# A change to a kernel

A Trainium2 kernel in raw Bass. Each change is traced through the code before it is run; then its result is given, and at the end why.

## The inputs

From the reference program:

~~~python
kernel_name = 'mk_dlrm_tower_d1_rec_r8_e66ad3'
~~~

The reference program's inputs, by name, type and shape:

~~~text
r_dense_features: float32 [2048, 128]
ids: int32 [2048, 26]
tbl_0: float32 [12500, 128]
tbl_1: float32 [1250, 128]
tbl_2: float32 [1250, 128]
tbl_3: float32 [1250, 128]
tbl_4: float32 [1000, 128]
tbl_5: float32 [1000, 128]
tbl_6: float32 [1250, 128]
tbl_7: float32 [12500, 128]
tbl_8: float32 [12500, 128]
tbl_9: float32 [125000, 128]
tbl_10: float32 [12500, 128]
tbl_11: float32 [1000, 128]
tbl_12: float32 [1250, 128]
tbl_13: float32 [1000, 128]
tbl_14: float32 [12500, 128]
tbl_15: float32 [12500, 128]
tbl_16: float32 [1000, 128]
tbl_17: float32 [1250, 128]
tbl_18: float32 [1000, 128]
tbl_19: float32 [12500, 128]
tbl_20: float32 [1000, 128]
tbl_21: float32 [1250, 128]
tbl_22: float32 [1000, 128]
tbl_23: float32 [1000, 128]
tbl_24: float32 [12500, 128]
tbl_25: float32 [1250, 128]
W_top1: float32 [607, 512]
b_top1: float32 [512]
W_top2: float32 [512, 256]
b_top2: float32 [256]
W_top3: float32 [256, 1]
~~~

## The kernel

This version passes the check below.

~~~python
from contextlib import ExitStack
import concourse.bass as bass
from concourse import mybir
F32 = mybir.dt.float32
I32 = mybir.dt.int32
U32 = mybir.dt.uint32
F32R = mybir.dt.float32r
ALU = mybir.AluOpType
ACT = mybir.ActivationFunctionType
B, D, F = 2048, 128, 26
C = F + 1
T = 128
PAIR = 2 * T
NP = B // PAIR
N1, N2 = 512, 256
QUAD = 4
GS = T // 4
BLK = 4 * C
BLKC = 4 * F
GB = 4
NG = GS // GB
HALF = C // 2
RPC = 9
KP = RPC * HALF
NCH = C * HALF // KP
M1, M2 = N1 // 128, N2 // 128
SEL = 7
VS = 1000
VC = -(-VS // 128)
VR = VS - 128 * (VC - 1)
STAGES = BLKC * GS // (VC * D)
RING = 3
EARLY = 2
NGATHER = F - SEL
QUADS = [range(k, min(k + QUAD, NGATHER)) for k in range(0, NGATHER, QUAD)]
NQ = len(QUADS)
HIGH = -(1 << 12)
def feature_order(sizes):
    last = [n for n in range(F) if sizes[n] == VS][-SEL:]
    return [n for n in range(F) if n not in last] + last
def pair_rows():
    rows = [C * p + k for p in range(C - 1) for k in range(HALF)]
    return rows + list(range(HALF, 2 * HALF))
PIECES = ((slice(0, 128), slice(0, VC - 1)), (slice(0, VR), slice(VC - 1, VC)))
def selections(q, first, second):
    n, early = NQ, 0 if first else EARLY if second else 1
    if not (first or second):
        q, n = q - 1, n - 1
        if q < 0:
            return range(0)
    return range(early + q * (SEL - early) // n, early + (q + 1) * (SEL - early) // n)
def program(nc, x_t, ids, ids_t, tables, w_dense, w_pairs, b1, w2, b2, w3, out):
    ctx = ExitStack()
    with ctx:
        def sb(name, shape, dt=F32):
            return ctx.enter_context(nc.sbuf_tensor(name, shape, dt))
        def ps(name):
            return ctx.enter_context(nc.psum_tensor(name, [128, 512], F32))
        def sem(name):
            return ctx.enter_context(nc.semaphore(name))
        square = nc.dram_tensor("square", (C * F, PAIR), F32, kind="Internal").ap()
        ident = sb("ident", [128, 128])
        index = [sb(f"index{a}", [T, F], I32) for a in range(2)]
        rows = [sb(f"rows{a}", [T, NGATHER, D]) for a in range(2)]
        feats = [sb(f"feats{a}", [D, GS, 4, C]) for a in range(2)]
        prods = [sb(f"prods{a}", [128, BLKC, GS]) for a in range(2)]
        piece = [prods[n].rearrange("p c g -> p (c g)")[:, k * VC * D:(k + 1) * VC * D]
                 .rearrange("p (c d) -> p c d", c=VC) for n in range(2) for k in range(STAGES)]
        masked = piece[-1]
        pairs = sb("pairs", [KP, NCH, PAIR])
        ids_all = sb("ids_all", [128, SEL, PAIR], I32)
        row_of = sb("row_of", [128, VC], I32)
        onehot = [sb(f"onehot{k}", [128, VC, PAIR], F32R) for k in range(RING)]
        high = [sb(f"high{k}", [128, VC, D], F32R) for k in range(SEL)]
        low = [sb(f"low{k}", [128, VC, D], F32R) for k in range(SEL)]
        dense = sb("dense", [D, B])
        h1 = sb("h1", [128, M1, PAIR])
        h2 = sb("h2", [128, M2, PAIR])
        wdense = sb("wdense", [D, 2, N1])
        wpairs = sb("wpairs", [KP, NCH, N1])
        w2s = sb("w2s", [128, M1, N2])
        w3s = sb("w3s", [128, M2])
        b1s = sb("b1s", [128, M1])
        b2s = sb("b2s", [128, M2])
        y = sb("y", [T, B // T])
        p_turn = [ps(f"p_turn{k}") for k in range(2)]
        p_gram = [ps(f"p_gram{k}") for k in range(2)]
        p_sel = [ps(f"p_sel{k}") for k in range(2)]
        p_mlp = ps("p_mlp")
        p_rows = ps("p_rows")
        def bank1(m, tail):
            return (p_turn + p_sel)[m] if tail else p_mlp
        def bank2(m, tail):
            return p_gram[m] if tail else p_mlp
        s_zero = sem("s_zero")
        s_ident = sem("s_ident")
        s_row_of = sem("s_row_of")
        s_rows_kept = sem("s_rows_kept")
        s_dense = sem("s_dense")
        s_weights = sem("s_weights")
        s_wdense = sem("s_wdense")
        s_table = [sem(f"s_table{k}") for k in range(SEL)]
        s_masked = sem("s_masked")
        s_high = sem("s_high")
        s_low = sem("s_low")
        s_index = [sem(f"s_index{a}") for a in range(2)]
        s_rows = [[sem(f"s_rows{a}_{q}") for q in range(NQ)] for a in range(2)]
        s_turned = sem("s_turned")
        s_feats = sem("s_feats")
        s_fdense = sem("s_fdense")
        s_ids_all = sem("s_ids_all")
        s_onehot = sem("s_onehot")
        s_sel = sem("s_sel")
        s_fsel = sem("s_fsel")
        s_gram = sem("s_gram")
        s_prods = sem("s_prods")
        s_stored = [sem(f"s_stored{a}") for a in range(2)]
        s_pairs = sem("s_pairs")
        s_last = [sem(f"s_last{c}") for c in range(NCH)]
        s_h1 = sem("s_h1")
        s_h1r = sem("s_h1r")
        s_h2 = sem("s_h2")
        s_h2r = sem("s_h2r")
        s_y = sem("s_y")
        s_yr = sem("s_yr")
        s_out = sem("s_out")
        s_passed = sem("s_passed")
        block = ctx.enter_context(nc.Block())
        @block.sync
        def _(sp):
            def load_index(i, a):
                sp.dma_start(index[a][:, :], ids[bass.ds((2 * i + a) * T, T), :]).then_inc(s_index[a], 16)
            def load_ids_all(i):
                src = ids_t[:, bass.ds(i * PAIR, PAIR)]
                src = src.rearrange("(o k) s -> o k s", o=1).to_broadcast([128, SEL, PAIR])
                sp.dma_start(ids_all[:, :, :], src).then_inc(s_ids_all, 16)
            def load_weights():
                sp.dma_start(wdense[:, :, :], w_dense.rearrange("a d n -> d a n")).then_inc(s_weights, 16)
                sp.dma_start(wpairs[:, :, :], w_pairs.rearrange("c p n -> p c n")).then_inc(s_weights, 16)
                sp.dma_start(w2s[:, :, :], w2.rearrange("(k p) n -> p k n", p=128)).then_inc(s_weights, 16)
                sp.dma_start(w3s[:, :], w3).then_inc(s_weights, 16)
                sp.dma_start(b1s[:, :], b1).then_inc(s_weights, 16)
                sp.dma_start(b2s[:, :], b2).then_inc(s_weights, 16)
            for a in range(2):
                load_index(0, a)
            for k in range(SEL):
                t = tables[F - 1 - k]
                whole = 128 * (VC - 1)
                raw = piece[k % STAGES]
                if k >= STAGES:
                    sp.wait_ge(s_low, 2 * (k - STAGES + 1))
                sp.dma_start(raw[:, 0:VC - 1, :], t[0:whole, :].rearrange("(c p) d -> p c d", p=128))\
                  .then_inc(s_table[k], 16)
                sp.dma_start(raw[0:VR, VC - 1, :], t[whole:VS, :]).then_inc(s_table[k], 16)
                if k == 0:
                    load_ids_all(0)
                if k == 1:
                    sp.dma_start(dense[:, 0:PAIR], x_t[:, 0:PAIR]).then_inc(s_dense, 16)
            def store(i, a, first=False):
                sp.wait_ge(s_prods, (2 * i + a + 1) * NG)
                sp.sem_inc(s_passed, 1)
                if a == 0 and not first:
                    sp.wait_ge(s_pairs, 64 * i)
                for j in range(4):
                    dst = square.rearrange("(f g) s -> f g s", g=F)
                    lo = a * T + j * GS
                    sp.dma_start(dst[:, :, lo:lo + GS], prods[a][C * j:C * j + C, F * j:F * j + F, :])\
                      .then_inc(s_stored[a], 16)
            def read_back(i, tiles, first=False):
                for a in tiles:
                    sp.wait_ge(s_stored[a], 64 * i + 64)
                    sp.sem_inc(s_passed, 1)
                if not first:
                    sp.wait_ge(s_h1, M1 * i)
                at, n = tiles[0] * T, len(tiles) * T
                for c in range(NCH):
                    done = s_last[c] if tiles == (1,) else s_pairs
                    k = min(RPC, C - 1 - c * RPC)
                    src = bass.AP(square.tensor, C * RPC * c * PAIR + at,
                                  [[C * PAIR, k], [PAIR, HALF], [1, n]])
                    sp.dma_start(pairs[0:k * HALF, c, at:at + n], src).then_inc(done, 16)
                src = bass.AP(square.tensor, HALF * PAIR + at, [[PAIR, HALF], [1, n]])
                sp.dma_start(pairs[KP - HALF:KP, NCH - 1, at:at + n], src).then_inc(done, 16)
            def pair(i, first=False, second=False, last=False):
                if not first:
                    store(i - 1, 1, first=second)
                    read_back(i - 1, (0, 1), first=second)
                if not last:
                    sp.wait_ge(s_onehot, SEL * (i + 1))
                    sp.sem_inc(s_passed, 1)
                    load_ids_all(i + 1)
                    sp.wait_ge(s_turned, NQ * (2 * i + 1))
                    sp.sem_inc(s_passed, 1)
                    load_index(i + 1, 0)
                if first:
                    sp.dma_start(dense[:, PAIR:B], x_t[:, PAIR:B]).then_inc(s_dense, 16)
                store(i, 0, first=first)
                if not last:
                    sp.wait_ge(s_turned, NQ * (2 * i + 2))
                    sp.sem_inc(s_passed, 1)
                    load_index(i + 1, 1)
                if first:
                    load_weights()
                if last:
                    read_back(i, (0,))
            pair(0, first=True)
            pair(1, second=True)
            with sp.Fori(2, NP - 1) as i:
                pair(i)
            pair(NP - 1, last=True)
            store(NP - 1, 1)
            read_back(NP - 1, (1,))
            sp.wait_ge(s_yr, NP + 1)
            sp.dma_start(out, y[:, :]).then_inc(s_out, 16)
            sp.wait_ge(s_out, 16)
        @block.gpsimd
        def _(pool):
            def pair(i, first=False):
                for a in range(2):
                    pool.wait_ge(s_index[a], 16 * (i + 1))
                    pool.sem_inc(s_passed, 1)
                    for q, quad in enumerate(QUADS):
                        if not first:
                            pool.wait_ge(s_turned, NQ * (2 * i - 2 + a) + q + 1)
                            pool.sem_inc(s_passed, 1)
                        for f in quad:
                            pool.indirect_dma_start(
                                out=rows[a][:, f, :], out_offset=None, in_=tables[f],
                                in_offset=bass.IndirectOffsetOnAxis(
                                    ap=index[a][:, f:f + 1].bitcast(U32), axis=0),
                            ).then_inc(s_rows[a][q], 16)
            pool.iota(row_of[:, :], pattern=[[128, VC]], base=0, channel_multiplier=1).then_inc(s_row_of, 1)
            pool.wait_ge(s_zero, 1)
            pool.affine_select(out=ident[:, :], in_=ident[:, :], compare_op=ALU.not_equal, fill=1.0,
                               base=0, pattern=[[-1, 128]], channel_multiplier=1).then_inc(s_ident, 1)
            pair(0, first=True)
            pair(1)
            with pool.Fori(2, NP) as i:
                pair(i)
        @block.tensor
        def _(pe):
            def turn(i, a, q, first=False):
                n = NQ * (2 * i + a) + q
                quad = QUADS[q]
                pe.wait_ge(s_rows[a][q], 16 * len(quad) * (i + 1))
                if not (first and a == 0 and q < 2):
                    pe.wait_ge(s_feats, n - 1)
                for k, f in enumerate(quad):
                    mm = pe.transpose(p_turn[(NQ * a + q) % 2][:, k * T:k * T + T], rows[a][:, f, :],
                                      ident[:, :])
                mm.then_inc(s_turned, 1)
            def select(i, k, first=False, second=False):
                n = SEL * i + k
                pe.wait_ge(s_onehot, n + 1)
                if first or second:
                    pe.wait_ge(s_high, 2 * (k + 1))
                    pe.wait_ge(s_low, 2 * (k + 1))
                if not (first and k < 2):
                    pe.wait_ge(s_fsel, n - 1 if SEL % 2 == 0 or k > 0 else n)
                for c in range(VC):
                    r = 128 if c < VC - 1 else VR
                    hot = onehot[k % RING][0:r, c, :]
                    for part in (high, low):
                        mm = pe.matmul(p_sel[k % 2][:, 0:PAIR], part[k][0:r, c, :], hot,
                                       start=(c == 0 and part is high),
                                       stop=(c == VC - 1 and part is low))
                mm.then_inc(s_sel, 1)
            def gram(i, a, banks):
                t = 2 * i + a
                if banks[0] == 0:
                    pe.wait_ge(s_feats, NQ * (t + 1))
                    pe.wait_ge(s_fsel, SEL * (i + 1))
                    pe.wait_ge(s_fdense, t + 1)
                for b in banks:
                    n = NG * t + b
                    if not (isinstance(n, int) and n < 2):
                        pe.wait_ge(s_prods, n - 1)
                    for k in range(GB):
                        group = feats[a][:, GB * b + k, :, :].rearrange("d j f -> d (j f)")
                        mm = pe.matmul(p_gram[b % 2][0:BLK, BLKC * k:BLKC * k + BLKC], group,
                                       feats[a][:, GB * b + k, :, 1:C], start=True, stop=True)
                    mm.then_inc(s_gram, 1)
            def layer1(i, m, first=False):
                if m >= 1:
                    pe.wait_ge(s_h1r, M1 * i + m)
                elif not first:
                    pe.wait_ge(s_yr, i)
                cols = slice(128 * m, 128 * m + 128)
                pe.matmul(bank1(m, False)[:, 0:PAIR], wdense[:, 0, cols], dense[:, bass.ds(i * PAIR, PAIR)],
                          start=True, stop=False)
                if m == 0:
                    pe.wait_ge(s_pairs, 64 * (i + 1))
                for c in range(NCH):
                    mm = pe.matmul(bank1(m, False)[:, 0:PAIR], wpairs[:, c, cols], pairs[:, c, :],
                                   start=False, stop=(c == NCH - 1))
                mm.then_inc(s_h1, 1)
            def layer1_dense(tile):
                for m in range(M1):
                    pe.matmul(bank1(m, True)[:, 0:T], wdense[:, 0, 128 * m:128 * m + 128],
                              dense[:, tile * T:tile * T + T], start=True, stop=False)
            def layer1_pairs(own, last=False):
                for c in range(NCH):
                    if last:
                        pe.wait_ge(s_last[c], 32 if c == NCH - 1 else 16)
                    elif c == 0:
                        pe.wait_ge(s_pairs, 64 * NP)
                    for m in range(M1):
                        mm = pe.matmul(bank1(m, True)[:, 0:T], wpairs[:, c, 128 * m:128 * m + 128],
                                       pairs[:, c, own], start=False, stop=(c == NCH - 1))
                        if c == NCH - 1:
                            mm.then_inc(s_h1, 1)
            def layer2(u, own, blocks=range(M2), tail=False):
                if not tail:
                    pe.wait_ge(s_h1r, M1 * (u + 1))
                for m in blocks:
                    if not tail and m >= 1:
                        pe.wait_ge(s_h2r, M2 * u + m)
                    for k in range(M1):
                        if tail and m == 0:
                            pe.wait_ge(s_h1r, M1 * u + k + 1)
                        mm = pe.matmul(bank2(m, tail)[:, 0:own.stop - own.start],
                                       w2s[:, k, 128 * m:128 * m + 128], h1[:, k, own],
                                       start=(k == 0), stop=(k == M1 - 1))
                    mm.then_inc(s_h2, 1)
            def layer3(u, own):
                for a in range(own.start // T, own.stop // T):
                    for k in range(M2):
                        if a == own.start // T and (k == 0 or own.stop - own.start == T):
                            pe.wait_ge(s_h2r, M2 * u + (k + 1 if own.stop - own.start == T else M2))
                        mm = pe.matmul(p_mlp[:, a:a + 1], h2[:, k, a * T:a * T + T], w3s[:, k:k + 1],
                                       start=(k == 0), stop=(k == M2 - 1))
                mm.then_inc(s_y, 1)
            both = slice(0, PAIR)
            def pair(i, first=False, second=False, last=False):
                if second:
                    gram(0, 1, range(NG))
                for q in range(NQ):
                    turn(i, 0, q, first)
                    if q < 2 and not (first or second):
                        gram(i - 1, 1, range(4 * q, 4 * q + 2))
                        if q == 0:
                            select(i, 0)
                        gram(i - 1, 1, range(4 * q + 2, 4 * q + 4))
                    for k in selections(q, first, second):
                        select(i, k, first, second)
                if second:
                    pe.wait_ge(s_weights, 96)
                    pe.wait_ge(s_wdense, 1)
                    pe.wait_ge(s_dense, 32)
                for q in range(NQ):
                    turn(i, 1, q, first)
                    if q < 2:
                        for b in range(4 * q, 4 * q + 4, 2):
                            if not first:
                                layer1(i - 1, b // 2, first=second)
                            gram(i, 0, (b, b + 1))
                    if first and q < EARLY:
                        select(1, q, second=True)
                    if q in (2, 3) and not (first or last):
                        layer2(i - 1, both, (q - 2,))
                    if q == NQ - 1 and not (first or last):
                        layer3(i - 1, both)
                    if q >= NQ - M2 and last:
                        layer2(i - 1, both, (q - NQ + M2,))
            pe.wait_ge(s_ident, 1)
            pair(0, first=True)
            pair(1, second=True)
            with pe.Fori(2, NP - 1) as i:
                pair(i)
            pair(NP - 1, last=True)
            gram(NP - 1, 1, range(NG))
            layer1_dense(2 * (NP - 1))
            layer3(NP - 2, both)
            layer1_pairs(slice(0, T))
            pe.wait_ge(s_prods, 2 * NP * NG)
            layer2(NP - 1, slice(0, T), tail=True)
            layer1_dense(2 * NP - 1)
            pe.wait_ge(s_yr, NP - 1)
            layer3(NP - 1, slice(0, T))
            layer1_pairs(slice(T, PAIR), last=True)
            layer2(NP, slice(T, PAIR), tail=True)
            pe.wait_ge(s_yr, NP)
            layer3(NP, slice(T, PAIR))
        @block.scalar
        def _(act):
            def keep(i, a, q, first=False):
                quad = QUADS[q]
                act.wait_ge(s_turned, NQ * (2 * i + a) + q + 1)
                dst = feats[a][:, :, :, 1 + quad[0]:1 + quad[-1] + 1].rearrange("d g j f -> d f j g")
                src = p_turn[(NQ * a + q) % 2][:, 0:len(quad) * T].rearrange("d (f j g) -> d f j g", j=4, g=GS)
                nc.scalar.activation(dst, src, ACT.Copy).then_inc(s_feats, 1)
            def high_bits(k):
                for m, (p, c) in enumerate(PIECES):
                    act.wait_ge(s_masked, 2 * k + m + 1)
                    nc.scalar.activation(high[k][p, c, :], masked[p, c, :], ACT.Copy).then_inc(s_high, 1)
            def keep_dense(i, a):
                src = dense[:, bass.ds((2 * i + a) * T, T)].rearrange("d (j g) -> d j g", j=4)
                nc.scalar.activation(feats[a][:, :, :, 0].rearrange("d g j -> d j g"), src,
                                     ACT.Copy).then_inc(s_fdense, 1)
            def keep_selected(i, k, first=False):
                f = C - 1 - k
                if k == 0 and not first:
                    act.wait_ge(s_gram, NG * 2 * i)
                act.wait_ge(s_sel, SEL * i + k + 1)
                for a in range(2):
                    src = p_sel[k % 2][:, a * T:a * T + T].rearrange("d (j g) -> d j g", j=4)
                    ins = nc.scalar.activation(feats[a][:, :, :, f].rearrange("d g j -> d j g"), src, ACT.Copy)
                ins.then_inc(s_fsel, 1)
            def keep_prods(i, a, banks, first=False):
                t = 2 * i + a
                if first and a == 1:
                    act.wait_ge(s_low, 2 * SEL)
                if banks[0] == 0 and not first:
                    act.wait_ge(s_stored[a], 64 * i)
                for b in banks:
                    act.wait_ge(s_gram, NG * t + b + 1)
                    src = p_gram[b % 2][0:BLK, 0:GB * BLKC].rearrange("p (g c) -> p c g", g=GB)
                    nc.scalar.activation(prods[a][0:BLK, :, GB * b:GB * b + GB], src, ACT.Copy)\
                      .then_inc(s_prods, 1)
            def pair(i, first=False, second=False):
                if not first:
                    act.wait_ge(s_gram, NG * (2 * i - 1))
                keep_dense(i, 0)
                if second:
                    keep_prods(0, 1, range(NG), first=True)
                for q in range(NQ):
                    keep(i, 0, q, first)
                    if not (first or second) and q < 2:
                        keep_prods(i - 1, 1, range(4 * q, 4 * q + 4))
                    if second and q == 0:
                        for k in range(EARLY):
                            keep_selected(i, k)
                    if q == 1 and not (first or second):
                        keep_selected(i, 0)
                    for k in selections(q, first, second):
                        if first and k + 2 < SEL:
                            high_bits(k + 2)
                        keep_selected(i, k, first)
                keep_dense(i, 1)
                for q in range(NQ):
                    keep(i, 1, q, first)
                    if q < 2:
                        keep_prods(i, 0, range(4 * q, 4 * q + 4), first=first)
            for k in range(2):
                high_bits(k)
            act.wait_ge(s_dense, 16)
            pair(0, first=True)
            act.wait_ge(s_dense, 32)
            pair(1, second=True)
            with act.Fori(2, NP) as i:
                pair(i)
            keep_prods(NP - 1, 1, range(NG))
        @block.vector
        def _(dve):
            def split(k):
                dve.wait_ge(s_table[k], 32)
                if k > 0:
                    dve.wait_ge(s_high, 2 * k)
                    dve.wait_ge(s_low, 2 * k)
                raw = piece[k % STAGES]
                for p, c in PIECES:
                    nc.vector.tensor_scalar(masked[p, c, :].bitcast(I32), raw[p, c, :].bitcast(I32),
                                            HIGH, None, ALU.bitwise_and).then_inc(s_masked, 1)
                dve.wait_ge(s_masked, 2 * (k + 1))
                for p, c in PIECES:
                    nc.vector.tensor_tensor(low[k][p, c, :], raw[p, c, :], masked[p, c, :],
                                            ALU.subtract).then_inc(s_low, 1)
            def make_onehot(i, k, first=False):
                if k == 0:
                    dve.wait_ge(s_ids_all, 16 * (i + 1))
                if k >= RING:
                    dve.wait_ge(s_sel, SEL * i + k - RING + 1)
                elif k == 0 and not first:
                    dve.wait_ge(s_sel, SEL * i)
                at = ids_all[:, k, :]
                at = bass.AP(at.tensor, at.offset, [list(at.ap[0]), [0, VC], [1, PAIR]])
                of = p_rows[:, 0:VC].bitcast(I32)
                of = bass.AP(of.tensor, of.offset, [list(of.ap[0]), [1, VC], [0, PAIR]])
                nc.vector.tensor_tensor(onehot[k % RING][:, :, :], at, of, ALU.is_equal).then_inc(s_onehot, 1)
            def relu1(u, own, m, tail=False):
                dve.wait_ge(s_h1, M1 * u + m + 1)
                nc.vector.tensor_scalar(h1[:, m, own], bank1(m, tail)[:, 0:own.stop - own.start],
                                        b1s[:, m:m + 1], 0.0, ALU.add, ALU.max).then_inc(s_h1r, 1)
            def relu2(u, own, m, tail=False):
                dve.wait_ge(s_h2, M2 * u + m + 1)
                nc.vector.tensor_scalar(h2[:, m, own], bank2(m, tail)[:, 0:own.stop - own.start],
                                        b2s[:, m:m + 1], 0.0, ALU.add, ALU.max).then_inc(s_h2r, 1)
            def result(u, tile, own):
                own = slice(own.start // T, own.stop // T)
                dve.wait_ge(s_y, u + 1)
                nc.vector.tensor_copy(y[:, bass.ds(tile, own.stop - own.start)], p_mlp[:, own])\
                         .then_inc(s_yr, 1)
            nc.vector.memset(ident[:, :], 0.0).then_inc(s_zero, 1)
            dve.wait_ge(s_row_of, 1)
            nc.vector.tensor_copy(p_rows[:, 0:VC].bitcast(I32), row_of[:, :]).then_inc(s_rows_kept, 1)
            dve.wait_ge(s_rows_kept, 1)
            for k in range(SEL):
                split(k)
                make_onehot(0, k, first=True)
            def pair(i, second=False, last=False):
                own = slice(0, PAIR)
                for k in range(RING, SEL):
                    make_onehot(i, k)
                if second:
                    dve.wait_ge(s_weights, 96)
                    nc.vector.tensor_tensor(wdense[:, 0, :], wdense[:, 0, :], wdense[:, 1, :], ALU.add)\
                             .then_inc(s_wdense, 1)
                for m in range(M1):
                    relu1(i - 1, own, m)
                    if m % 2 == 1 and not last:
                        make_onehot(i + 1, m // 2)
                for m in range(M2):
                    relu2(i - 1, own, m)
                result(i - 1, 2 * (i - 1), own)
                if not last:
                    for k in range(M1 // 2, RING):
                        make_onehot(i + 1, k)
            for k in range(RING):
                make_onehot(1, k)
            pair(1, second=True)
            with dve.Fori(2, NP - 1) as i:
                pair(i)
            pair(NP - 1, last=True)
            for a in range(2):
                own = slice(a * T, a * T + T)
                for m in range(M1):
                    relu1(NP - 1 + a, own, m, tail=True)
                for m in range(M2):
                    relu2(NP - 1 + a, own, m, tail=True)
                result(NP - 1 + a, 2 * (NP - 1) + a, own)
def kernel(**inputs):
    import numpy as np
    import concourse.bacc as bacc
    from concourse.bass_utils import run_bass_kernel_spmd
    w1 = np.asarray(inputs["W_top1"])
    order = feature_order([inputs[f"tbl_{n}"].shape[0] for n in range(F)])
    place = [0] + [1 + n for n in order]
    f, g = np.triu_indices(C, k=1)
    row_of = {(int(p), int(q)): D + n for n, (p, q) in enumerate(zip(f, g))}
    rows = [row_of[tuple(sorted((place[r // F], place[r % F + 1])))] for r in pair_rows()]
    ids = np.asarray(inputs["ids"])[:, order]
    arrays = {
        "in_x_t": np.ascontiguousarray(np.asarray(inputs["r_dense_features"]).T),
        "in_ids": np.ascontiguousarray(ids),
        "in_ids_t": np.ascontiguousarray(ids.T[:F - 1 - SEL:-1]),
        "in_w_dense": np.ascontiguousarray(np.stack([w1[0:D], w1[D + len(f):]])),
        "in_w_pairs": np.ascontiguousarray(w1[rows].reshape(NCH, KP, N1)),
        "in_b1": np.ascontiguousarray(np.asarray(inputs["b_top1"]).reshape(M1, 128).T),
        "in_w2": np.ascontiguousarray(inputs["W_top2"]),
        "in_b2": np.ascontiguousarray(np.asarray(inputs["b_top2"]).reshape(M2, 128).T),
        "in_w3": np.ascontiguousarray(np.asarray(inputs["W_top3"]).reshape(M2, 128).T),
    }
    for n in range(F):
        arrays[f"in_table_{n}"] = np.ascontiguousarray(inputs[f"tbl_{order[n]}"])
    nc = bacc.Bacc("TRN2", target_bir_lowering=False, num_devices=1)
    ap = {k: nc.dram_tensor(k, a.shape, mybir.dt.from_np(a.dtype), kind="ExternalInput").ap()
          for k, a in arrays.items()}
    out = nc.dram_tensor("out_y", (T, B // T), F32, kind="ExternalOutput").ap()
    program(nc, ap["in_x_t"], ap["in_ids"], ap["in_ids_t"], [ap[f"in_table_{n}"] for n in range(F)],
            ap["in_w_dense"], ap["in_w_pairs"], ap["in_b1"], ap["in_w2"], ap["in_b2"], ap["in_w3"],
            out)
    r = run_bass_kernel_spmd(nc, [arrays], core_ids=[0])
    return np.ascontiguousarray(r.results[0]["out_y"].T).reshape(B, 1)
~~~

## The check

Each version is built for the chip and then run in the instruction-level simulator with its race detector on. The run must end, and the outputs must be finite and agree with the reference within bounds. A version can fail by a data race, a semaphore race, a deadlock, NaN or inf, wrong values, a read of memory that it has not written, or a refusal by the build. The simulator fills memory that was never written with NaN and refuses most reads of bytes that still belong to an earlier tile.

## Change 1, to the kernel above

~~~diff
--- before.py
+++ after.py
@@ -15,10 +15,15 @@
 N1, N2 = 512, 256
 QUAD = 4
 GS = T // 4
-BLK = 4 * C
-BLKC = 4 * F
-GB = 4
+COLS = 4
+EACH = 4 // COLS
+WIDE = 128 // COLS
+BLK = EACH * C
+BLKC = EACH * F
+GB = 16
 NG = GS // GB
+NH = NG // 2
+RISE = WIDE * (COLS - 1) + BLK
 HALF = C // 2
 RPC = 9
 KP = RPC * HALF
@@ -28,7 +33,7 @@
 VS = 1000
 VC = -(-VS // 128)
 VR = VS - 128 * (VC - 1)
-STAGES = BLKC * GS // (VC * D)
+STAGES = 3
 RING = 3
 EARLY = 2
 NGATHER = F - SEL
@@ -64,9 +69,8 @@
         rows = [sb(f"rows{a}", [T, NGATHER, D]) for a in range(2)]
         feats = [sb(f"feats{a}", [D, GS, 4, C]) for a in range(2)]
         prods = [sb(f"prods{a}", [128, BLKC, GS]) for a in range(2)]
-        piece = [prods[n].rearrange("p c g -> p (c g)")[:, k * VC * D:(k + 1) * VC * D]
-                 .rearrange("p (c d) -> p c d", c=VC) for n in range(2) for k in range(STAGES)]
-        masked = piece[-1]
+        piece = [sb(f"piece{k}", [128, VC, D]) for k in range(STAGES)]
+        masked = sb("masked", [128, VC, D])
         pairs = sb("pairs", [KP, NCH, PAIR])
         ids_all = sb("ids_all", [128, SEL, PAIR], I32)
         row_of = sb("row_of", [128, VC], I32)
@@ -164,7 +168,8 @@
                 for j in range(4):
                     dst = square.rearrange("(f g) s -> f g s", g=F)
                     lo = a * T + j * GS
-                    sp.dma_start(dst[:, :, lo:lo + GS], prods[a][C * j:C * j + C, F * j:F * j + F, :])\
+                    at, part = WIDE * (j // EACH) + C * (j % EACH), F * (j % EACH)
+                    sp.dma_start(dst[:, :, lo:lo + GS], prods[a][at:at + C, part:part + F, :])\
                       .then_inc(s_stored[a], 16)
             def read_back(i, tiles, first=False):
                 for a in tiles:
@@ -267,7 +272,7 @@
                 mm.then_inc(s_sel, 1)
             def gram(i, a, banks):
                 t = 2 * i + a
-                if banks[0] == 0:
+                if 0 in banks:
                     pe.wait_ge(s_feats, NQ * (t + 1))
                     pe.wait_ge(s_fsel, SEL * (i + 1))
                     pe.wait_ge(s_fdense, t + 1)
@@ -276,9 +281,11 @@
                     if not (isinstance(n, int) and n < 2):
                         pe.wait_ge(s_prods, n - 1)
                     for k in range(GB):
-                        group = feats[a][:, GB * b + k, :, :].rearrange("d j f -> d (j f)")
-                        mm = pe.matmul(p_gram[b % 2][0:BLK, BLKC * k:BLKC * k + BLKC], group,
-                                       feats[a][:, GB * b + k, :, 1:C], start=True, stop=True)
+                        for tile in range(COLS):
+                            js = slice(EACH * tile, EACH * tile + EACH)
+                            group = feats[a][:, GB * b + k, js, :].rearrange("d j f -> d (j f)")
+                            mm = pe.matmul(p_gram[b % 2][WIDE * tile:WIDE * tile + BLK, BLKC * k:BLKC * k + BLKC], group,
+                                           feats[a][:, GB * b + k, js, 1:C], start=True, stop=True)
                     mm.then_inc(s_gram, 1)
             def layer1(i, m, first=False):
                 if m >= 1:
@@ -337,10 +344,10 @@
                 for q in range(NQ):
                     turn(i, 0, q, first)
                     if q < 2 and not (first or second):
-                        gram(i - 1, 1, range(4 * q, 4 * q + 2))
+                        gram(i - 1, 1, range(NH * q, NH * q + (NH + 1) // 2))
                         if q == 0:
                             select(i, 0)
-                        gram(i - 1, 1, range(4 * q + 2, 4 * q + 4))
+                        gram(i - 1, 1, range(NH * q + (NH + 1) // 2, NH * q + NH))
                     for k in selections(q, first, second):
                         select(i, k, first, second)
                 if second:
@@ -350,10 +357,10 @@
                 for q in range(NQ):
                     turn(i, 1, q, first)
                     if q < 2:
-                        for b in range(4 * q, 4 * q + 4, 2):
+                        for m in range(2 * q, 2 * q + 2):
                             if not first:
-                                layer1(i - 1, b // 2, first=second)
-                            gram(i, 0, (b, b + 1))
+                                layer1(i - 1, m, first=second)
+                            gram(i, 0, range(NH * m // 2, NH * (m + 1) // 2))
                     if first and q < EARLY:
                         select(1, q, second=True)
                     if q in (2, 3) and not (first or last):
@@ -414,8 +421,8 @@
                     act.wait_ge(s_stored[a], 64 * i)
                 for b in banks:
                     act.wait_ge(s_gram, NG * t + b + 1)
-                    src = p_gram[b % 2][0:BLK, 0:GB * BLKC].rearrange("p (g c) -> p c g", g=GB)
-                    nc.scalar.activation(prods[a][0:BLK, :, GB * b:GB * b + GB], src, ACT.Copy)\
+                    src = p_gram[b % 2][0:RISE, 0:GB * BLKC].rearrange("p (g c) -> p c g", g=GB)
+                    nc.scalar.activation(prods[a][0:RISE, :, GB * b:GB * b + GB], src, ACT.Copy)\
                       .then_inc(s_prods, 1)
             def pair(i, first=False, second=False):
                 if not first:
@@ -426,7 +433,7 @@
                 for q in range(NQ):
                     keep(i, 0, q, first)
                     if not (first or second) and q < 2:
-                        keep_prods(i - 1, 1, range(4 * q, 4 * q + 4))
+                        keep_prods(i - 1, 1, range(NH * q, NH * q + NH))
                     if second and q == 0:
                         for k in range(EARLY):
                             keep_selected(i, k)
@@ -440,7 +447,7 @@
                 for q in range(NQ):
                     keep(i, 1, q, first)
                     if q < 2:
-                        keep_prods(i, 0, range(4 * q, 4 * q + 4), first=first)
+                        keep_prods(i, 0, range(NH * q, NH * q + NH), first=first)
             for k in range(2):
                 high_bits(k)
             act.wait_ge(s_dense, 16)
~~~

### Trace

1. The diff, hunk by hunk.
 - Constants: COLS=4, EACH=1, WIDE=32, BLK=27, BLKC=26, GB=16, NG=2, NH=1, RISE=32·3+27=123. STAGES stays 3 (104·32//1024 was 3).
 - `piece` and `masked` become their own SBUF tensors instead of views of `prods`.
 - `store`: source partitions become 32j to 32j+27, columns 0:26 of `prods[a]`; `s_stored` increments unchanged.
 - `gram`: the guard becomes `0 in banks`; four matmuls per group, each at partition 32·tile of `p_gram[b % 2]`.
 - `pair` on the tensor engine: bank ranges written with NH, two places; `layer1` takes m.
 - `keep_prods`: reads `p_gram[b % 2][0:RISE, 0:416]`, writes `prods[a][0:123, :, 16b:16b+16]`.
 - `pair` on the scalar engine: two bank ranges become range(q, q+1).

2. Space. `prods` was 2·104·32·4 = 26624 bytes per partition. It is now 2·26·32·4 = 6656, plus four staging tensors of 8·128·4 = 4096, or 16384. The sum is 23040, which is smaller than before. Allocation closes.

3. Do the new staging tensors have writers before their readers? `raw[:, 0:VC - 1, :]` and `raw[0:VR, VC - 1, :]` are loaded, each adding 16 to `s_table[k]`. `split` waits for 32 and reads only through PIECES, which are exactly those two pieces (VR=104). Slot reuse at k=3 waits `s_low >= 2`, by which time table 0's two subtractions are complete. `masked` is rewritten after `s_high >= 2k` and `s_low >= 2k`. `high_bits` reads `masked[p, c, :]` after `s_masked`. Every byte read there was written.

4. Matmul legality. Output starts are 0, 32, 64 and 96, with 27 rows each, so each lies in one quadrant. The Trainium skill's TensorE page gives a column tile by the output's start partition at 0/32/64/96. Operands have K=128 rows, stationary width 27, moving width 26. The last column used is 15·26+26 = 416, below 512 fp32, so one bank holds it. The operand dtypes are the same fp32. This is legal.

5. Can one start=True matmul spoil another's result in the bank? Each matmul is a complete group (`start=True, stop=True`). The PSUM page says that clearing affects bits, not data, and no later matmul accumulates onto these results. Results stand.

6. Bank ranges on the tensor engine. For tile a=0, m=0 gives range(0,0), m=1 gives range(0,1), m=2 gives range(1,1), m=3 gives range(1,2). Banks 0 and 1 are each done once. The empty ranges skip the guard because `0 in banks` is false, and the increment sits inside the loop, so `mm` is never touched unset. For tile a=1 inside the loop: q=0 gives range(0,1) then range(1,1); q=1 gives range(1,2) then range(2,2). Again two banks. Calls with range(NG) give 0 and 1.

7. Could the changed count deadlock `s_gram` and `s_prods`?
 - Tile t=0: n=0 and 1 skip the wait. Tile 1: n=2 waits `s_prods >= 1`, n=3 waits 2. Both come from tile 0's copies, whose `s_gram` waits are 1 and 2.
 - Middle, i=3: on entry the scalar engine waits `s_gram >= 2·5 = 10`, met by tiles 0 to 4. Tensor runs turn(3,0,0), then gram tile 5 bank 0 with n=10, waiting `s_prods >= 9`; the scalar queue has completed ten copies by the end of pair 2. It then copies bank 0 at `s_gram >= 11`. After turn(3,0,1), bank 1 waits `s_prods >= 10`, and the copy waits 12. `keep_selected(3,0)` waits `s_gram >= 12`, already reached.
 - Last, NP=8: gram tile 15 uses n=30 and 31, waiting 29 and 30; the tail waits `s_prods >= 32`, the total of 16 tiles times 2.
 The parity b%2 equals n%2 because NG is even, so waiting n-1 frees the right bank. No cycle appears.

8. `prods` reuse. `keep_prods` at bank 0 waits `s_stored[a] >= 64 * i`, and four stores of 16 still make 64. `store` waits (2i+a+1)·2 copies. The old aliasing with `piece` is gone, and the surviving `s_low` wait is only stricter. `feats` overwrites are still held by `s_gram >= NG * (2 * i - 1)` and `NG * 2 * i`.

9. Stored values. Group j writes rows 32j to 32j+26: row c, column f is feature c times feature f+1 for samples 32j+g. With EACH=1, `at` = 32j and `part` = 0, so `prods[a][32j:32j+27, 0:26, :]` goes to samples a·128+32j onward. That is the intended `square` layout, and `read_back` is untouched. The stores themselves read only real products.

10. Which partitions does the new evacuation read? `src = p_gram[b % 2][0:RISE, 0:GB * BLKC]` covers partitions 0 to 122. Tile writes cover 0–26, 32–58, 64–90 and 96–122. That leaves 27–31, 59–63 and 91–95, fifteen partitions by 416 columns, inside the read. The old read was 0:108 of a 108-row matmul output, with no holes.

11. Does anything else fill those holes before the first copy? `p_gram` banks are separate PSUM tensors. Other writers are only `bank2(m, True)` in the tail, after every gram. There is no memset of `p_gram`; the only memset is on `ident`. Does a matmul's quadrant effect supply data? The PSUM page says that inactive partitions of a written quadrant get the bit set and the data untouched. So the holes remain never-written.

12. Is that read harmless because no store uses the gap rows? On values it is: `store` skips them. But the activation at `keep_prods(0, 0, ...)`, bank 0, still takes those partitions as input, and the simulator has filled them with NaN. The check names a read of unwritten memory as a failure in itself. The first read occurs in pair 0 on every schedule, long before any output exists.

13. Weighing. Space, tile positions, counts, bank alternation and the square layout all hold. The one fault is certain: the scalar copy over 0:123 spans gap partitions no instruction has written. The forecast is a never-written read at the first PSUM evacuation. A report of the same event as NaN on the way is the nearest alternative.

Verdict before the run: it reads memory that it has not written, or goes out of bounds (chance of passing: 10 in 100).

### Result

The version read memory that it had not written, or went out of bounds.

~~~text
RuntimeError: Attempt to read data for psum tensor p_gram0 (id: 3) accessed memory that's partially uninitialized
~~~

## Trying a fix

Steps 10 to 12 found this. The `p_gram0` of the message is the bank tensor `p_gram[0]`, and its unwritten part is partitions 27–31, 59–63 and 91–95, which the copy over `[0:RISE, ...]` crosses. Both banks need defined gap rows before their first matmul.

~~~diff
--- before.py
+++ after.py
@@ -371,4 +371,5 @@
                         layer2(i - 1, both, (q - NQ + M2,))
             pe.wait_ge(s_ident, 1)
+            pe.wait_ge(s_zero, 3)
             pair(0, first=True)
             pair(1, second=True)
@@ -499,4 +500,6 @@
                          .then_inc(s_yr, 1)
             nc.vector.memset(ident[:, :], 0.0).then_inc(s_zero, 1)
+            for k in range(2):
+                nc.vector.memset(p_gram[k][:, :], 0.0).then_inc(s_zero, 1)
             dve.wait_ge(s_row_of, 1)
             nc.vector.tensor_copy(p_rows[:, 0:VC].bitcast(I32), row_of[:, :]).then_inc(s_rows_kept, 1)
~~~

Both banks are zeroed before any tensor work, and `s_zero` reaches exactly 3. Matmuls with `start=True` overwrite their own cells and leave the zeroed gaps readable. The copy follows through `s_gram`. The pool's wait for 1 still names the `ident` memset, which comes first on its queue. No space is added and no cycle arises. The remaining risk is a second fault behind the first read, in the new store layout or counts. Chance of passing: 88 in 100.

The patched version passed the check.

The pass confirms that the unwritten gap rows were the fault; the patched version was not run on a chip. The patch keeps the column tiles and only quiets the check: it gives the gap rows a value that no store ever takes. "Before their first matmul" is too strict: the gaps need values before the first copy; a whole-bank memset must precede the matmuls. The wait also holds back the first transposes, which use `p_turn`. Placed before the first `gram`, it would spare them. Evacuating 27 rows per tile in `keep_prods` would read no gap.

## Why change 1 failed

The deciding rule is the check's own: a copy's read of PSUM that was not written fails, whether or not its value is used. Before the change, one 108-row output matched the 0:108 read, so no gap existed. The memsets change no result, since `store` takes only 27 rows at 0, 32, 64 and 96. By the code, a chip would copy stale words into unused rows, so only the checker objects (not run).

The trace in hindsight. Steps 10 to 12 decided it. Recounted, 23040 bytes of staging and product tensors, 416 columns, 15 gap partitions, the `s_gram` and `s_prods` values for tiles 0, 1, 5 and 15, and the total of 32 all hold. The result settles step 12's point that an unused gap row still counts as a read, and step 13's alternative of a NaN report. The patched version passed with the same tile positions, bank ranges, `s_gram` and `s_prods` counts and stores, which agrees with steps 4 to 9 as far as the simulator goes.

To carry over. When a matmul output is split into column tiles at 32-partition starts with fewer than 32 rows each, check whether one evacuation spans the gap rows and whether anything writes them before its first read.
